# A change to a kernel

A Trainium2 kernel in raw Bass. Each change is traced through the code before it is run; then its result is given, and at the end why.

## The inputs

From the reference program:

~~~python
kernel_name = 'mk_decoder_postln_d1_seqx_r4_3c2bed'
~~~

The reference program's inputs, by name, type and shape:

~~~text
x: float32 [1, 2048, 256]
ctx_1024: float32 [1, 1601, 256]
L0_attn_W_in: float32 [256, 256]
L0_attn_b_in: float32 [256]
L0_attn_log_A: float32 [16, 16]
L0_attn_B_p: float32 [16, 16]
L0_attn_C_p: float32 [16, 16]
L0_attn_W_out: float32 [256, 256]
L0_attn_b_out: float32 [256]
L0_attn_gamma: float32 [256]
L0_attn_beta: float32 [256]
L0_xattn_Wq: float32 [256, 512]
L0_xattn_Wk: float32 [256, 512]
L0_xattn_Wv: float32 [256, 512]
L0_xattn_Wo: float32 [512, 256]
L0_xattn_bo: float32 [256]
L0_ffn_router_w: float32 [16, 256]
L0_ffn_gate_up_proj: float32 [16, 256, 512]
L0_ffn_down_proj: float32 [16, 256, 256]
L0_ffn_shared_gate_w: float32 [1024, 256]
L0_ffn_shared_up_w: float32 [1024, 256]
L0_ffn_shared_down_w: float32 [256, 1024]
~~~

## The kernel

This version passes the check below. Parts that the changes do not touch are left out, as marked.

~~~python
from contextlib import ExitStack
import concourse.bass as bass
from concourse import mybir
F32 = mybir.dt.float32
F32R = mybir.dt.float32r
I32 = mybir.dt.int32
ALU = mybir.AluOpType
ACT = mybir.ActivationFunctionType
AX = mybir.AxisListType
P = 128
S, D = 2048, 256
TILES = S // P
DK = D // P
KEYS = 1601
KEYS_PAD = 1602
KT = (KEYS + P - 1) // P
LAST = KEYS - (KT - 1) * P
HEADS, DH = 8, 64
HID = HEADS * DH
PAIRS = HEADS // 2
QC = 512
CHUNKS = S // QC
QT = QC // P
EPS = 1e-5
KC = [(0, 402), (402, 400), (802, 400), (1202, 400)]
def before_attention(nc, io, mem):
    K1, K2, V, ident = mem["K1"], mem["K2"], mem["V"], mem["ident"]
    with ExitStack() as ctx:
        def sb(name, shape, dt=F32):
            return ctx.enter_context(nc.sbuf_tensor(name, shape, dt))
        def sem(name):
            return ctx.enter_context(nc.semaphore(name))
# ... lines 33 to 41 left out
        cols = sb("cols", [P, 4, DK])
# ... lines 43 to 51 left out
        banks = [ctx.enter_context(nc.psum_tensor(f"bank_a{i}", [P, 512], F32)) for i in range(8)]
# ... lines 53 to 93 left out
        def _(sp):
            sp.dma_start(w_in[:], io["w_inT"].rearrange("(k p) n -> p k n", p=P)).then_inc(d_small, 16)
            sp.dma_start(cols[:], io["cols"]).then_inc(d_small, 16)
# ... lines 97 to 103 left out
            for i, n in enumerate(("b_out", "gamma", "beta", "bo")):
# ... lines 105 to 114 left out
            for g in range(G):
                sp.wait_ge(g_x1b, g + 1)
                sp.dma_start(io["x1b"].rearrange("(t p) n -> p t n", p=P)[:, 4 * g:4 * g + 4, :],
# ... lines 118 to 121 left out
        def _(pool):
# ... lines 123 to 132 left out
            def xb(g):
                pool.wait_ge(d_xring[g % 2], 16 * (g // 2 + 1))
                for t in range(4):
                    ins = pool.tensor_tensor(xring[:, g % 2, t], xring[:, g % 2, t], rows[:, 2, :], ALU.add)
                    ins.then_inc(g_xb, 1)
            def inverse(n, g, ready, done):
                pool.wait_ge(ready, 4 * (g + 1))
                link(pool.tensor_scalar(ve[:, n, 4 * g:4 * g + 4], mv[:, n, 4 * g:4 * g + 4, 1], EPS, None, ALU.add))
                pool.tensor_tensor(rstd[:, n, 4 * g:4 * g + 4], ve[:, n, 4 * g:4 * g + 4], mhalf[:], ALU.pow
                                   ).then_inc(done, 1)
            def x1b(g):
                pool.wait_ge(p_t, 4 * (g + 1))
                pool.wait_ge(v_x1, 4 * (g + 1))
                for t in range(4 * g, 4 * g + 4):
                    ins = pool.tensor_tensor(z[:, t, :], z[:, t, :], rows[:, 3, :], ALU.add)
# ... lines 148 to 150 left out
            for g in range(G + 2):
                if g < G:
                    inverse(0, g, v_mv1, g_rstd1)
                if 1 <= g <= G:
                    inverse(1, g - 1, v_mv2, g_rstd2)
                if g + 2 < G:
                    xb(g + 2)
                if g >= 2:
                    x1b(g - 2)
        @block.scalar
        def _(act):
            act.wait_ge(d_small, 16 * 8)
            act.activation(decay[:, 0], cols[:, 1], ACT.Exp).then_inc(a_exp, 1)
            act.wait_ge(prep, 3)
            for n in range(8):
                c, e = n // 2, n % 2
                act.wait_ge(p_in, n + 1)
                act.activation(state[:, e, c * 512:(c + 1) * 512], banks[n % 2][:], ACT.Identity,
                               bias=bB[:, e:e + 1], scale=cols[:, 2, e:e + 1]).then_inc(a_u, 1)
# ... lines 170 to 176 left out
            def value(n):
                rows_n = P if n < KT - 1 else LAST
                act.wait_ge(p_v, n + 1)
                act.activation(V[0:rows_n, n, :], banks[6 + n % 2][0:rows_n, :], ACT.Copy).then_inc(a_v, 1)
            def transposed(t):
# ... lines 182 to 184 left out
                act.activation(x1Tb[:, t % 2], banks[t % 2][:, 0:D].rearrange("p (k n) -> p k n", k=DK),
# ... lines 186 to 193 left out
        def _(dve):
# ... lines 195 to 201 left out
            dve.tensor_tensor(bB[:], cols[:, 0], cols[:, 2], ALU.mult).then_inc(prep, 1)
            dve.tensor_scalar(decay[:, 1], decay[:, 0], 1.0, None, ALU.add).then_inc(prep, 1)
            dve.wait_ge(prep, 2)
            dve.reciprocal(decay[:, 2], decay[:, 1]).then_inc(prep, 1)
            for k in range(DK):
                dve.tensor_scalar(w_out[:, k], w_out[:, k], cols[:, 3, k:k + 1], None, ALU.mult).then_inc(prep, 1)
            dve.wait_ge(prep, 3)
            for n in range(8):
# ... lines 210 to 214 left out
                dve.tensor_tensor_scan(u, decay[:, 2, e:e + 1].to_broadcast([P, 512]), u,
                                       state[:, e, c * 512 - 1:c * 512] if c else 0.0,
                                       ALU.mult, ALU.add).then_inc(v_scan, 1)
# ... lines 218 to 224 left out
            def norm_a(t):
                dve.wait_ge(p_out, t + 1)
                dve.tensor_tensor(z[:, t], banks[2 + t % 2][:, 0:D], rows[:, 0, :], ALU.add).then_inc(v_z, 1)
                dve.wait_ge(v_z, t + 1)
                link(dve.bn_stats(stats[:, t % 4, 0, :], z[:, t]))
                dve.bn_aggr(mv[:, 0, t], stats[:, t % 4, 0, :]).then_inc(v_mv1, 1)
            def norm_b(t):
# ... lines 232 to 234 left out
                link(dve.scalar_tensor_tensor(z[:, t], z[:, t], mv[:, 0, t, 0:1], rows[:, 1, :], ALU.subtract, ALU.mult))
                dve.scalar_tensor_tensor(z[:, t], z[:, t], rstd[:, 0, t:t + 1], xring[:, (t // 4) % 2, t % 4],
                                         ALU.mult, ALU.add).then_inc(v_b, 1)
                dve.wait_ge(v_b, t + 1)
                link(dve.bn_stats(stats[:, t % 4, 1, :], z[:, t]))
                dve.bn_aggr(mv[:, 1, t], stats[:, t % 4, 1, :]).then_inc(v_mv2, 1)
            def norm_c(t):
                if t % 4 == 0:
                    dve.wait_ge(g_rstd2, t // 4 + 1)
                dve.tensor_scalar(z[:, t], z[:, t], mv[:, 1, t, 0:1], rstd[:, 1, t:t + 1],
                                  ALU.subtract, ALU.mult).then_inc(v_x1, 1)
# ... lines 246 to 258 left out
        def _(pe):
            for n in range(8):
# ... lines 261 to 266 left out
                for k in range(DK):
                    mm = pe.matmul(banks[n % 2][:], w_in[:, k, e * P:(e + 1) * P], xT[:, k, c * 512:(c + 1) * 512],
                                   start=(k == 0), stop=(k == DK - 1))
                mm.then_inc(p_in, 1)
# ... lines 271 to 275 left out
            def out_proj(t):
# ... lines 277 to 279 left out
                for k in range(DK):
                    mm = pe.matmul(banks[2 + t % 2][:, 0:D], state[:, k, t * P:(t + 1) * P], w_out[:, k, :],
                                   start=(k == 0), stop=(k == DK - 1))
                mm.then_inc(p_out, 1)
            def key(n):
                p, j = kunits[n]
                k0, kn = KC[j]
                if n >= 2:
                    pe.wait_ge(v_klo, 2 * (n - 1))
                for k in range(DK):
                    mm = pe.matmul(banks[4 + n % 2][:, 0:kn], wk[:, k, p * P:(p + 1) * P], ctxT[:, k, k0:k0 + kn],
                                   start=(k == 0), stop=(k == DK - 1))
                mm.then_inc(p_k, 1)
            def val(n):
                rows_n = P if n < KT - 1 else LAST
                if n >= 2:
                    pe.wait_ge(a_v, n - 1)
                for k in range(DK):
                    mm = pe.matmul(banks[6 + n % 2][0:rows_n, :], ctxT[:, k, n * P:n * P + rows_n], wv[:, k, :],
                                   start=(k == 0), stop=(k == DK - 1))
                mm.then_inc(p_v, 1)
            def transpose(t):
                pe.wait_ge(v_x1, t + 1)
                if t >= 2:
                    pe.wait_ge(a_t, t - 1)
                for k in range(DK):
                    mm = pe.transpose(banks[t % 2][:, k * P:(k + 1) * P], z[:, t, k * P:(k + 1) * P], ident[:])
# ... lines 307 to 315 stand in the diff
    with ExitStack() as ctx:
        def sb(name, shape, dt=F32):
            return ctx.enter_context(nc.sbuf_tensor(name, shape, dt))
        def sem(name):
            return ctx.enter_context(nc.semaphore(name))
        wq = sb("wq", [P, DK, HID])
        wo = sb("wo", [P, PAIRS, D])
        x1T = sb("x1T", [P, DK, QC])
        x1 = sb("x1", [P, QT, D])
        Q1 = sb("Q1", [P, 2, 2, QC], F32R)
        Q2 = sb("Q2", [P, 2, 2, QC], F32R)
        probs = sb("probs", [P, RING, 2 * QC])
        accD = sb("accD", [P, 2 * QC])
        accG = sb("accG", [P, 2 * QC])
        ones = sb("ones", [P, DH])
        o_raw = sb("o_raw", [P, QC])
        rsum = sb("rsum", [P, QC])
        oT = sb("oT", [P, PAIRS, QC])
        mxp = sb("mxp", [P, 2, 2 * QT, len(KC)])
        nm = sb("nm", [P, 2, 2 * QT])
        mrow = sb("mrow", [2 * QT, 2, P], F32R)
        st6 = sb("st6", [P, QT, 6])
        mv3 = sb("mv3", [P, QT, 2])
        ve3 = sb("ve3", [P, QT])
        rstd3 = sb("rstd3", [P, QT])
        eps3 = sb("eps3", [P, QT])
        mhalf3 = sb("mhalf3", [P, QT])
        st = [ctx.enter_context(nc.psum_tensor(f"st{i}", [P, 2 * QC], F32)) for i in range(2)]
        av = ctx.enter_context(nc.psum_tensor("av", [P, QC], F32))
        misc = ctx.enter_context(nc.psum_tensor("misc", [P, QC], F32))
        mx = [ctx.enter_context(nc.psum_tensor(f"mx{i}", [P, QC], F32)) for i in range(2)]
        d_w, d_x1Tc, d_x1c, d_x2 = sem("d_w"), sem("d_x1Tc"), sem("d_x1c"), sem("d_x2")
        d_q2 = [sem(f"d_q2_{i}") for i in range(2)]
        d_m = [sem(f"d_m_{i}") for i in range(2)]
        p_q, a_hi, v_lo = sem("p_q"), sem("a_hi"), sem("v_lo")
        p_mx, v_mx, v_nm, p_mT, v_mT = sem("p_mx"), sem("v_mx"), sem("v_nm"), sem("p_mT"), sem("v_mT")
        p_qk = sem("p_qk")
        a_probs = sem("a_probs")
        p_pv = sem("p_pv")
# ... lines 355 to 373 stand in the diff
        @block.sync
        def _(sp):
            sp.dma_start(wq[:], io["wq"].rearrange("(k p) n -> p k n", p=P)).then_inc(d_w, 16)
            sp.dma_start(x1T[:], io["x1T"].rearrange("(k p) n -> p k n", p=P)[:, :, 0:QC]).then_inc(d_x1Tc, 16)
            sp.dma_start(wo[:], io["wo"].rearrange("(k p) n -> p k n", p=P)).then_inc(d_w, 16)
            sp.dma_start(x1[:], io["x1b"].rearrange("(t p) n -> p t n", p=P)[:, 0:QT, :]).then_inc(d_x1c, 16)
            def queries(F, par, n):
                sp.wait_ge(a_hi, (F + 1) * 2)
                sp.sem_inc(s_free, 1)
                if n:
                    sp.wait_ge(p_qk, SEED + (F - 1) * KT)
                sp.sem_inc(s_free, 1)
                sp.dma_start(Q2[0:DH, par].bitcast(F32), Q1[0:DH, par].bitcast(F32)).then_inc(d_q2[par], 16)
            def maxima(F, par):
                sp.wait_ge(v_mT, F + 1)
                sp.sem_inc(s_free, 1)
# ... lines 390 to 398 stand in the diff
                    if p == PAIRS - 2 and not last:
                        sp.wait_ge(p_q, (c + 1) * PAIRS)
                        sp.sem_inc(s_free, 1)
# ... lines 402 to 421 stand in the diff
            pool.memset(ones[:], 1.0).then_inc(g_ones, 1)
            pool.wait_ge(g_ones, 1)
            pool.memset(mhalf3[:], -0.5).then_inc(g_ones, 1)
# ... lines 425 to 433 stand in the diff
                            pool.wait_ge(p_sum, SEED + c * PAIRS + p)
                            pool.wait_ge(v_add, c * PAIRS + (p + 1))
                            so_far = accD
                        else:
# ... lines 438 to 451 stand in the diff
            act.sem_inc(a_av, SEED)
            def q_high(F, par, h, n):
                act.wait_ge(p_q, F + 1)
                if n and h == 0:
                    act.wait_ge(p_qk, SEED + (F - 1) * KT)
                act.activation(Q1[0:DH, par, h], mx[par][DH * h:DH * h + DH, :], ACT.Copy).then_inc(a_hi, 1)
            def exp(c, p, t):
                g = p * KT + t
                s, r = g % RING, rows_of(t)
                act.wait_ge(p_qk, SEED + c * PAIRS * KT + (g + 1))
                act.wait_ge(p_pv, c * PAIRS * KT + (g + 1))
                old = (t - RING) % KT
                if old < 2:
                    act.wait_ge(v_add, c * PAIRS + (p + 1))
                else:
                    since = p + (1 if t >= RING else 0)
                    act.wait_ge(g_add, c * PAIRS * G_ADDS + (since * G_ADDS + (old - 1)))
# ... lines 469 to 477 stand in the diff
                    if ahead:
                        q_high(F, parity(p), 0, True)
# ... lines 480 to 493 stand in the diff
                for h in range(2):
                    dve.wait_ge(a_hi, F * 2 + (h + 1))
                    ins = dve.tensor_tensor(Q1[DH:P, par, h], mx[par][DH * h:DH * h + DH, :],
# ... lines 497 to 567 stand in the diff
            for begun in (p_qk, p_sum, p_wo):
                pe.sem_inc(begun, SEED)
            def q_proj(pair, par):
                for k in range(DK):
                    mm = pe.matmul(mx[par][:], wq[:, k, pair * P:(pair + 1) * P], x1T[:, k, :],
                                   start=(k == 0), stop=(k == DK - 1))
                mm.then_inc(p_q, 1)
            def max_scores(F, pair, par, use, n):
                u, j = (n - 1) // len(KC), (n - 1) % len(KC)
                h, i = u // QT, u % QT
                k0, kn = KC[j]
                if n == 1:
                    pe.wait_ge(v_lo, F * 2 + 2)
                if use is not None:
                    pe.wait_ge(v_mx, use + (n - 1))
                elif n >= 2:
                    pe.wait_ge(v_mx, n - 1)
                pe.matmul(mx[(par + n) % 2][:, 0:kn], Q1[:, par, h, i * P:(i + 1) * P], K1[:, 2 * pair + h, k0:k0 + kn],
                          start=True, stop=True).then_inc(p_mx, 1)
            def max_transpose(c, p):
                pe.wait_ge(v_nm, c * PAIRS + (p + 1))
                pe.wait_ge(v_misc, SEED + max_use(c, p))
                pe.transpose(misc[0:2 * QT, 0:P], nm[:, p % 2], ident[:]).then_inc(p_mT, 1)
            def scores_1(c, p, t):
                g, r = p * KT + t, rows_of(t)
                pe.wait_ge(a_probs, c * PAIRS * KT + (g + 1))
                for h in range(2):
                    pe.matmul(st[g % 2][0:r, h * QC:(h + 1) * QC], K1[:, 2 * p + h, t * P:t * P + r], Q1[:, p % 2, h],
                              start=True, stop=False)
            def scores_2(c, p, t):
                g, r = p * KT + t, rows_of(t)
                par = p % 2
                if t == 0:
                    pe.wait_ge(d_q2[par], (c * 2 + (p // 2 + 1)) * 16)
                    pe.wait_ge(d_m[par], (c * 2 + (p // 2 + 1)) * 32)
                for h in range(2):
                    mm = pe.matmul(st[g % 2][0:r, h * QC:(h + 1) * QC], K2[0:DH + 1, 2 * p + h, t * P:t * P + r],
                                   Q2[0:DH + 1, par, h], start=False, stop=True)
                mm.then_inc(p_qk, 1)
            def values(c, p, t):
                g, r = p * KT + t, rows_of(t)
                pe.wait_ge(a_probs, c * PAIRS * KT + (g + 3))
                if t == 0:
                    pe.wait_ge(a_av, SEED + c * PAIRS + p)
                for h in range(2):
# ... lines 613 to 662 stand in the diff
                        next_piece()
                        scores_2(c, p, t)
# ... lines 665 to 682 stand in the diff
ETILES = TILES + EXPERTS - 1
GRID_REV, GRID_THR, GRID_J = 0, EXPERTS, EXPERTS + TILES
def route_and_share(nc, io, mem):
    base, pos, te, ident = mem["base"], mem["pos"], mem["te"], mem["ident2"]
    with ExitStack() as ctx:
        def sb(name, shape, dt=F32):
            return ctx.enter_context(nc.sbuf_tensor(name, shape, dt))
        def sem(name):
            return ctx.enter_context(nc.semaphore(name))
        x2 = sb("x2", [P, TILES, D])
        x2s = sb("x2s", [P, TILES, D])
        x2T = sb("x2T", [P, DK, S])
        wr = sb("wr", [P, DK, EXPERTS])
        wg = sb("wg", [P, DK, SF])
        wu = sb("wu", [P, DK, SF])
        wd = sb("wd", [P, FK, D])
        upper = sb("upper", [P, P])
        allone = sb("allone", [P, P])
        grid = sb("grid", [P, EXPERTS + TILES + 2 * TILES])
        zero = sb("zero", [P, 4, D])
        silu = sb("silu", [P, 2, 512])
        hT = sb("hT", [P, FK, 512])
        lg = sb("lg", [P, TILES, EXPERTS])
        top = sb("top", [P, TILES])
# ... lines 707 to 718 left out
        bt = [ctx.enter_context(nc.psum_tensor(f"bt{i}", [P, 512], F32)) for i in range(2)]
        bg = [ctx.enter_context(nc.psum_tensor(f"bg{i}", [P, 512], F32)) for i in range(2)]
        bu = [ctx.enter_context(nc.psum_tensor(f"bu{i}", [P, 512], F32)) for i in range(2)]
        br = ctx.enter_context(nc.psum_tensor("br", [P, 512], F32))
# ... lines 723 to 733 left out
        def _(sp):
            sp.dma_start(ident[:], io["ident"]).then_inc(d_r, 16)
            sp.dma_start(x2[:], io["x2"].rearrange("(t p) n -> p t n", p=P)).then_inc(d_x2i, 16)
# ... lines 737 to 748 left out
        def _(pool):
# ... lines 750 to 758 left out
            for t in range(TILES):
                pool.tensor_scalar(x2s[:, t], x2[:, t], esc[:, 2, t:t + 1], 0.0, ALU.mult, ALU.add).then_inc(g_x2s, 1)
            pool.wait_ge(v_pos, 1)
            pool.wait_ge(d_zero, 16 * 2 * TILES // 4)
            for t in range(TILES):
                pool.wait_ge(g_x2s, t + 1)
                pool.indirect_dma_start(io["sorted_x"][:, :], bass.IndirectOffsetOnAxis(pos[:, t:t + 1], 0),
                                        x2s[:, t, :], None).then_inc(d_scatter, 16)
        @block.scalar
        def _(act):
            for t in range(TILES):
                act.wait_ge(p_tr, t + 1)
                act.activation(x2T[:, :, t * P:(t + 1) * P], bt[t % 2][:, 0:D].rearrange("p (k n) -> p k n", k=DK),
# ... lines 772 to 781 left out
            with act.Fori(1, CHUNKS) as c:
                gates(c)
        @block.vector
        def _(dve):
# ... lines 786 to 794 left out
            def choose():
# ... lines 796 to 800 left out
                step(dve.tensor_tensor(work[:, 1], work[:, 0], by_expert(grid[:, GRID_REV:GRID_REV + EXPERTS]), ALU.mult))
# ... lines 802 to 805 left out
                dve.tensor_scalar(esc[:, 1], esc[:, 0], 1.0, None, ALU.add).then_inc(v_score, 1)
                dve.wait_ge(v_score, 1)
                dve.reciprocal(esc[:, 2], esc[:, 1]).then_inc(v_score, 1)
            def count():
                dve.wait_ge(p_px, 1)
                dve.wait_ge(g_zero, 4)
                for t in range(TILES):
                    step(dve.tensor_tensor(carry[:, t + 1], bp[:, 256 + t * EXPERTS:256 + (t + 1) * EXPERTS], carry[:, t],
                                           ALU.add))
            def place():
# ... lines 816 to 818 left out
                step(dve.tensor_reduce(nt[:], work[:, 0], AX.X, ALU.add))
                step(dve.tensor_tensor_scan(incl[:], onesr[:], nt[:], 0.0, ALU.mult, ALU.add))
                step(dve.tensor_tensor(off[:, 0], incl[:], nt[:], ALU.subtract))
                step(dve.tensor_scalar(off[:, 1], off[:, 0], float(P), None, ALU.mult))
                step(dve.tensor_tensor(work[:, 0], bp[:, 0:256].rearrange("p (t n) -> p t n", n=EXPERTS),
                                       carry[:, 0:TILES, :], ALU.add))
                step(dve.tensor_tensor(work[:, 1], work[:, 0], by_expert(off[:, 1]), ALU.add))
                step(dve.tensor_tensor(work[:, 0], work[:, 1], oneh[:], ALU.mult))
                step(dve.tensor_reduce(posf[:], work[:, 0], AX.X, ALU.add))
                dve.tensor_copy(pos[:], posf[:]).then_inc(v_pos, 1)
            def experts():
                tiles = grid[:, GRID_J:GRID_J + 2 * TILES].unsqueeze(2).to_broadcast([P, 2 * TILES, EXPERTS])
                step(dve.tensor_tensor(cmpj[:], by_expert(incl[:], 2 * TILES), tiles, ALU.is_le))
                step(dve.tensor_reduce(tef[:, 0], cmpj[:], AX.X, ALU.add))
                step(dve.tensor_scalar(tef[:, 1], tef[:, 0], float(EXPERTS - 1), None, ALU.min))
                step(dve.tensor_copy(te[:], tef[:, 1]))
            def hidden(c, f):
                dve.wait_ge(a_silu, c * FK + (f + 1))
                dve.tensor_tensor(hT[:, f], silu[:, f % 2], bu[f % 2][:], ALU.mult).then_inc(v_h, 1)
            def residual(c):
                for i in range(QT):
                    dve.wait_ge(p_dn, c * QT + (i + 1))
                    t = c * QT + i
                    b = base[:, t] if isinstance(t, int) else base[:, bass.ds(t, 1), :].squeeze(1)
                    xx = x2[:, t] if isinstance(t, int) else x2[:, bass.ds(t, 1), :].squeeze(1)
                    dve.tensor_tensor(b, bt[i % 2][:, 0:D], xx, ALU.add).then_inc(v_base, 1)
# ... lines 845 to 849 left out
            residual(0)
            with dve.Fori(1, CHUNKS) as c:
                for f in range(FK):
                    hidden(c, f)
                residual(c)
        @block.tensor
        def _(pe):
            pe.wait_ge(d_r, 64)
            pe.wait_ge(d_x2i, 16)
            def logits(t):
                pe.wait_ge(a_tr, t + 1)
                for k in range(DK):
                    mm = pe.matmul(br[:, t * EXPERTS:(t + 1) * EXPERTS], x2T[:, k, t * P:(t + 1) * P], wr[:, k, :],
                                   start=(k == 0), stop=(k == DK - 1))
                if t == TILES - 1:
                    mm.then_inc(p_lg, 1)
            for t in range(TILES):
                if t >= 2:
                    pe.wait_ge(a_tr, t - 1)
                for k in range(DK):
                    mm = pe.transpose(bt[t % 2][:, k * P:(k + 1) * P], x2[:, t, k * P:(k + 1) * P], ident[:])
                mm.then_inc(p_tr, 1)
# ... lines 872 to 875 left out
            def gate_up(c, f):
                cols = slice(c * 512, (c + 1) * 512) if isinstance(c, int) else bass.ds(c * 512, 512)
                if f >= 2 or not isinstance(c, int):
                    pe.wait_ge(v_h, c * FK + max(f - 1, 0))
                for w, bank in ((wg, bg), (wu, bu)):
                    for k in range(DK):
                        mm = pe.matmul(bank[f % 2][:], w[:, k, f * P:(f + 1) * P], x2T[:, k, cols],
                                       start=(k == 0), stop=(k == DK - 1))
                mm.then_inc(p_gu, 1)
            def down(c):
                pe.wait_ge(v_h, (c + 1) * FK)
                for i in range(QT):
                    if i >= 2 or not isinstance(c, int):
                        pe.wait_ge(v_base, c * QT + max(i - 1, 0))
                    for f in range(FK):
                        mm = pe.matmul(bt[i % 2][:, 0:D], hT[:, f, i * P:(i + 1) * P], wd[:, f, :],
                                       start=(f == 0), stop=(f == FK - 1))
                    mm.then_inc(p_dn, 1)
# ... lines 894 to 905 left out
            with pe.Fori(1, CHUNKS) as c:
# ... lines 907 to 909 left out
UNROLL = 3
def experts(nc, io, mem):
    base, pos, te, ident = mem["base"], mem["pos"], mem["te"], mem["ident2"]
    with ExitStack() as ctx:
        def sb(name, shape, dt=F32):
            return ctx.enter_context(nc.sbuf_tensor(name, shape, dt))
        def sem(name):
            return ctx.enter_context(nc.semaphore(name))
# ... lines 918 to 932 left out
        bx = ctx.enter_context(nc.psum_tensor("bx", [P, 512], F32))
        bgu = [ctx.enter_context(nc.psum_tensor(f"bgu{i}", [P, 512], F32)) for i in range(UNROLL)]
        bh = ctx.enter_context(nc.psum_tensor("bh", [P, 512], F32))
        by = [ctx.enter_context(nc.psum_tensor(f"by{i}", [P, 512], F32)) for i in range(UNROLL)]
# ... lines 937 to 950 left out
        def _(sp):
# ... lines 952 to 954 left out
            def load(j, r):
                e = sp.value_load(te[0:1, bass.ds(j, 1)], min_val=0, max_val=EXPERTS - 1)
                sp.dma_start(xs[:, r], xs_rows[:, bass.ds(j, 1), :].squeeze(1)).then_inc(d_xs[r], 16)
                sp.dma_start(wgu[:, r], gu_rows[:, bass.ds(e * DK, DK), :]).then_inc(d_wgu[r], 16)
                sp.dma_start(wdn[:, r], dn_rows[:, bass.ds(e * DK, DK), :]).then_inc(d_wdn[r], 16)
            for r in range(UNROLL):
                load(r, r)
            with sp.Fori(0, (ETILES - 1) // UNROLL - 1) as i:
                for r in range(UNROLL):
                    sp.wait_ge(p_y, i * UNROLL + (r + 1))
                    sp.sem_inc(s_turn, 1)
# ... lines 966 to 974 left out
        def _(pool):
# ... lines 976 to 980 left out
            def store(j, r):
                pool.wait_ge(v_y, j + 1)
                pool.sem_inc(g_c4, 1)
                pool.dma_start(y_rows[:, bass.ds(j, 1), :].squeeze(1), ysb[:, r]).then_inc(d_y[r], 16)
# ... lines 985 to 990 left out
            for t in range(TILES):
                pool.indirect_dma_start(yg[:, t, :], None, io["sorted_y"][:, :],
                                        bass.IndirectOffsetOnAxis(pos[:, t:t + 1], 0)).then_inc(d_yg[t // 4], 16)
            for g in range(4):
                pool.wait_ge(v_mv4, 4 * (g + 1))
                pool.tensor_tensor(ve4[:, 4 * g:4 * g + 4], mv4[:, 4 * g:4 * g + 4, 1], eps4[:], ALU.add).then_inc(g_l4, 1)
                pool.wait_ge(g_l4, g + 1)
                pool.tensor_tensor(rstd4[:, 4 * g:4 * g + 4], ve4[:, 4 * g:4 * g + 4], mhalf4[:], ALU.pow).then_inc(g_r4, 1)
        @block.scalar
        def _(act):
            def copy_x(j, r):
                act.wait_ge(p_x, j + 1)
                act.activation(xsT[:, r], bx[:, 0:D], ACT.Copy).then_inc(a_x, 1)
# ... lines 1004 to 1018 left out
        def _(dve):
            def product(j, r):
                dve.wait_ge(a_s, j + 1)
                dve.tensor_tensor(h[:, r], sil[:, r], bgu[r][:, FE:2 * FE], ALU.mult).then_inc(v_hh, 1)
# ... lines 1023 to 1025 left out
            def copy_y(j, r, stored):
# ... lines 1027 to 1029 left out
                dve.tensor_copy(ysb[:, r], by[r][:, 0:D]).then_inc(v_y, 1)
# ... lines 1031 to 1043 left out
            for t in range(TILES + 4):
                if t < TILES:
                    if t % 4 == 0:
                        dve.wait_ge(d_yg[t // 4], 64)
                    dve.tensor_tensor(base[:, t], base[:, t], yg[:, t], ALU.add).then_inc(v_f, 1)
                    dve.wait_ge(v_f, t + 1)
                    dve.bn_stats(st7[:, t], base[:, t]).then_inc(v_st4, 1)
                    dve.wait_ge(v_st4, t + 1)
                    dve.bn_aggr(mv4[:, t], st7[:, t]).then_inc(v_mv4, 1)
# ... lines 1053 to 1058 left out
        def _(pe):
            def transpose_x(j, r, landed):
# ... lines 1061 to 1063 left out
                for k in range(DK):
                    mm = pe.transpose(bx[:, k * P:(k + 1) * P], xs[:, r, k * P:(k + 1) * P], ident[:])
                mm.then_inc(p_x, 1)
            def gate_up(j, r, landed):
                pe.wait_ge(d_wgu[r], landed)
                pe.wait_ge(a_x, j + 1)
                for k in range(DK):
                    mm = pe.matmul(bgu[r][:], xsT[:, r, k * P:(k + 1) * P], wgu[:, r, k, :], start=(k == 0), stop=(k == DK - 1))
                mm.then_inc(p_e, 1)
            def transpose_h(j, r):
# ... lines 1074 to 1076 left out
                for k in range(DK):
                    mm = pe.transpose(bh[:, k * P:(k + 1) * P], h[:, r, k * P:(k + 1) * P], ident[:])
                mm.then_inc(p_h, 1)
            def down(j, r, landed):
# ... lines 1081 to 1084 left out
                for k in range(DK):
                    mm = pe.matmul(by[r][:, 0:D], hTt[:, r, k * P:(k + 1) * P], wdn[:, r, k, :], start=(k == 0), stop=(k == DK - 1))
                mm.then_inc(p_y, 1)
# ... lines 1088 to 1103 left out
            last = (ETILES - 1) // UNROLL - 1
# ... lines 1105 to 1108 left out
def program(nc, io, stages=3):
# ... lines 1110 to 1117 left out
    if stages > 2:
        with ExitStack() as ctx:
            mem = {"base": ctx.enter_context(nc.sbuf_tensor("base", [P, TILES, D], F32)),
                   "ident2": ctx.enter_context(nc.sbuf_tensor("ident2", [P, P], F32)),
                   "pos": ctx.enter_context(nc.sbuf_tensor("pos", [P, TILES], mybir.dt.uint32)),
                   "te": ctx.enter_context(nc.sbuf_tensor("te", [P, 2 * TILES], I32))}
# ... lines 1124 to 1148 left out
    io, arrays = {}, {}
# ... lines 1150 to 1152 left out
        io[name] = nc.dram_tensor("in_" + name, a.shape, mybir.dt.from_np(a.dtype), kind="ExternalInput").ap()
    for name, shape in _SCRATCH.items():
        io[name] = nc.dram_tensor("scratch_" + name, shape, F32, kind="Internal").ap()
# ... lines 1156 to 1159 left out
~~~

## The check

Each version is built for the chip and then run in the instruction-level simulator with its race detector on. The run must end, and the outputs must be finite and agree with the reference within bounds. A version can fail by a data race, a semaphore race, a deadlock, NaN or inf, wrong values, a read of memory that it has not written, or a refusal by the build. The simulator fills memory that was never written with NaN and refuses most reads of bytes that still belong to an earlier tile.

## Change 1, to the kernel above

~~~diff
--- before.py
+++ after.py
@@ -307,9 +307,12 @@
                 mm.then_inc(p_t, 1)
             order(key, val, transpose, out_proj)
 STEP_MX = 1 + 2 * QT * len(KC)
-CHUNK_MX = PAIRS * STEP_MX + 2
+CHUNK_MISC = 2 * PAIRS + 2
 G_ADDS = KT - 2
 SEED = 1
+DIVIDE_AFTER = (4, 7, 10, 13)
+OUTPUT_AT = (6, 9)
+RESIDUAL_AFTER = [3 * (t - 1) for t in OUTPUT_AT]
 RING = 4
 def attention(nc, io, mem):
     K1, K2, V, ident = mem["K1"], mem["K2"], mem["V"], mem["ident"]
@@ -355,19 +358,19 @@
         v_add, g_add = sem("v_add"), sem("g_add")
         a_av, p_sum, v_misc, v_o = sem("a_av"), sem("p_sum"), sem("v_misc"), sem("v_o")
         p_wo, v_r, v_mv3, g_rs3, v_x2 = sem("p_wo"), sem("v_r"), sem("v_mv3"), sem("g_rs3"), sem("v_x2")
+        v_rsum = sem("v_rsum")
         v_stats = sem("v_stats")
         s_free = sem("s_free")
         v_link3, g_link3, g_ones = sem("v_link3"), sem("g_link3"), sem("g_ones")
         def rows_of(t):
             return P if t < KT - 1 else LAST
-        def mx_use(c, p, j):
-            return c * CHUNK_MX + STEP_MX * (p + 1) + j
-        def out_use(c, last):
-            return c * CHUNK_MX + STEP_MX * (PAIRS if last else PAIRS + 1)
         def max_use(c, p):
-            return c * 2 * PAIRS + max(2 * p - 1, 0)
+            return c * CHUNK_MISC + (2 * p + 2 if p else 0)
         def sum_use(c, p):
-            return c * 2 * PAIRS + min(2 * p + 2, 2 * PAIRS - 1)
+            return c * CHUNK_MISC + (2 * p + 5 if p < PAIRS - 1 else CHUNK_MISC + 1)
+        def out_use(c, a):
+            return (c + 1) * CHUNK_MISC + 2 + a
+        LAST_SUM_USE = CHUNKS * CHUNK_MISC
         def parity(p):
             return (p + 1) % 2
         block = ctx.enter_context(nc.Block())
@@ -390,9 +393,16 @@
                 for h in range(2):
                     sp.dma_start(Q2[DH:DH + 1, par, h, :].bitcast(F32), mrow[QT * h:QT * h + QT, par, :].bitcast(F32)
                                  ).then_inc(d_m[par], 16)
-            def chunk(c, last):
+            def store(c):
+                sp.wait_ge(v_x2, (c + 1) * QT)
+                sp.sem_inc(s_free, 1)
+                sp.dma_start(io["x2"].rearrange("(t p) n -> p t n", p=P)[:, bass.ds(c * QT, QT), :], x1[:]).then_inc(d_x2, 16)
+                sp.sem_inc(s_free, 1)
+            def chunk(c, first, last):
                 for p in range(PAIRS):
                     F = c * PAIRS + (p + 1)
+                    if p == 1 and not first:
+                        store(c - 1)
                     maxima(c * PAIRS + p, p % 2)
                     if not (last and p == PAIRS - 1):
                         queries(F, parity(p), True)
@@ -402,20 +412,18 @@
                         sp.sem_inc(s_free, 1)
                         sp.dma_start(x1T[:], io["x1T"].rearrange("(k p) n -> p k n", p=P)[:, :, bass.ds((c + 1) * QC, QC)]
                                      ).then_inc(d_x1Tc, 16)
-                sp.wait_ge(v_x2, (c + 1) * QT)
-                sp.sem_inc(s_free, 1)
-                sp.dma_start(io["x2"].rearrange("(t p) n -> p t n", p=P)[:, bass.ds(c * QT, QT), :], x1[:]).then_inc(d_x2, 16)
-                sp.sem_inc(s_free, 1)
-                sp.wait_ge(d_x2, (c + 1) * 16)
-                sp.sem_inc(s_free, 1)
-                if not last:
-                    sp.sem_inc(s_free, 1)
-                    sp.dma_start(x1[:], io["x1b"].rearrange("(t p) n -> p t n", p=P)[:, bass.ds((c + 1) * QT, QT), :]
-                                 ).then_inc(d_x1c, 16)
+                    if p == 1 and not first:
+                        sp.wait_ge(d_x2, c * 16)
+                        sp.sem_inc(s_free, 1)
+                        sp.dma_start(x1[:], io["x1b"].rearrange("(t p) n -> p t n", p=P)[:, bass.ds(c * QT, QT), :]
+                                     ).then_inc(d_x1c, 16)
             queries(0, 0, False)
-            with sp.Fori(0, CHUNKS - 1) as c:
-                chunk(c, False)
-            chunk(CHUNKS - 1, True)
+            chunk(0, True, False)
+            with sp.Fori(1, CHUNKS - 1) as c:
+                chunk(c, False, False)
+            chunk(CHUNKS - 1, False, True)
+            store(CHUNKS - 1)
+            sp.wait_ge(d_x2, CHUNKS * 16)
         @block.gpsimd
         def _(pool):
             pool.sem_inc(g_add, G_ADDS)
@@ -425,9 +433,17 @@
             pool.wait_ge(g_ones, 2)
             pool.memset(eps3[:], EPS).then_inc(g_ones, 1)
             pool.wait_ge(g_ones, 3)
-            def chunk(c):
+            def inverse(c):
+                pool.wait_ge(v_mv3, (c + 1) * QT)
+                pool.tensor_tensor(ve3[:], mv3[:, :, 1], eps3[:], ALU.add).then_inc(g_link3, 1)
+                pool.wait_ge(g_link3, c + 1)
+                pool.tensor_tensor(rstd3[:], ve3[:], mhalf3[:], ALU.pow).then_inc(g_rs3, 1)
+                pool.wait_ge(g_rs3, c + 1)
+            def chunk(c, first):
                 for p in range(PAIRS):
                     for n, t in enumerate(range(2, KT)):
+                        if p == 0 and t == KT - 1 and not first:
+                            inverse(c - 1)
                         r = rows_of(t)
                         pool.wait_ge(a_probs, (c * PAIRS + p) * KT + (2 + t + 1))
                         if n == 0:
@@ -438,14 +454,10 @@
                             so_far = accG
                             pool.wait_ge(g_add, (c * PAIRS + p) * G_ADDS + (G_ADDS + n))
                         pool.tensor_tensor(accG[0:r], so_far[0:r], probs[0:r, (p * KT + t) % RING], ALU.add).then_inc(g_add, 1)
-                pool.wait_ge(g_add, (c * PAIRS + PAIRS) * G_ADDS + G_ADDS)
-                pool.wait_ge(v_mv3, (c + 1) * QT)
-                pool.tensor_tensor(ve3[:], mv3[:, :, 1], eps3[:], ALU.add).then_inc(g_link3, 1)
-                pool.wait_ge(g_link3, c + 1)
-                pool.tensor_tensor(rstd3[:], ve3[:], mhalf3[:], ALU.pow).then_inc(g_rs3, 1)
-                pool.wait_ge(g_rs3, c + 1)
-            with pool.Fori(0, CHUNKS) as c:
-                chunk(c)
+            chunk(0, True)
+            with pool.Fori(1, CHUNKS) as c:
+                chunk(c, False)
+            inverse(CHUNKS - 1)
         @block.scalar
         def _(act):
             act.sem_inc(a_probs, 2)
@@ -469,9 +481,9 @@
                 act.activation(probs[0:r, s], st[g % 2][0:r, :], ACT.Exp, scale=DH ** -0.5).then_inc(a_probs, 1)
             def copy_av(c, p):
                 act.wait_ge(p_pv, (c * PAIRS + (p + 1)) * KT + RING)
-                act.wait_ge(v_o, SEED + c * PAIRS + p)
+                act.wait_ge(v_o, SEED + (c * PAIRS + p) * QT)
                 act.activation(o_raw[:], av[:], ACT.Copy).then_inc(a_av, 1)
-            def chunk(c, last):
+            def chunk(c, first, last):
                 for p in range(PAIRS):
                     ahead = not (last and p == PAIRS - 1)
                     F = c * PAIRS + (p + 1)
@@ -480,14 +492,17 @@
                         q_high(F, parity(p), 1, True)
                     if p > 0:
                         copy_av(c, p - 1)
+                    elif not first:
+                        copy_av(c - 1, PAIRS - 1)
                     for t in range(KT):
                         exp(c, p, t)
-                copy_av(c, PAIRS - 1)
             for h in range(2):
                 q_high(0, 0, h, False)
-            with act.Fori(0, CHUNKS - 1) as c:
-                chunk(c, False)
-            chunk(CHUNKS - 1, True)
+            chunk(0, True, False)
+            with act.Fori(1, CHUNKS - 1) as c:
+                chunk(c, False, False)
+            chunk(CHUNKS - 1, False, True)
+            copy_av(CHUNKS - 1, PAIRS - 1)
         @block.vector
         def _(dve):
             def q_low(F, par):
@@ -497,71 +512,95 @@
                                             Q1[0:DH, par, h].bitcast(F32), ALU.subtract).then_inc(v_lo, 1)
                 dve.wait_ge(v_lo, F * 2 + 2)
                 dve.sem_inc(v_mx, 1)
-            def piece_maxima(F, use, par):
+            def piece_maxima(F, par, between):
                 for u in range(2 * QT):
                     for j, (k0, kn) in enumerate(KC):
                         n = len(KC) * u + j + 1
                         dve.wait_ge(p_mx, F * (STEP_MX - 1) + n)
                         dve.tensor_reduce(mxp[:, par, u, j:j + 1], mx[(par + n) % 2][:, 0:kn], AX.X, ALU.max
                                           ).then_inc(v_mx, 1)
-                dve.wait_ge(v_mx, use + STEP_MX)
+                        if n in between:
+                            between[n]()
+                dve.wait_ge(v_mx, F * STEP_MX + STEP_MX)
                 dve.tensor_reduce(nm[:, par], mxp[:, par], AX.X, ALU.max, negate=True).then_inc(v_nm, 1)
             def max_row(F, par):
                 dve.wait_ge(p_mT, F + 1)
                 dve.tensor_copy(mrow[:, par], misc[0:2 * QT, 0:P]).then_inc(v_mT, 1)
                 dve.wait_ge(v_mT, F + 1)
                 dve.sem_inc(v_misc, 1)
-            def divide(c, p):
+            def divide(c, p, i):
                 S0 = c * PAIRS + p
-                dve.wait_ge(p_sum, SEED + S0 + 1)
-                dve.wait_ge(v_o, SEED + S0)
-                dve.reciprocal(rsum[:], misc[:]).then_inc(v_misc, 1)
-                dve.wait_ge(v_misc, SEED + sum_use(c, p) + 1)
-                dve.wait_ge(a_av, SEED + S0 + 1)
-                if p == 0:
-                    dve.wait_ge(p_wo, SEED + c * QT)
-                dve.tensor_tensor(oT[:, p], o_raw[:], rsum[:], ALU.mult).then_inc(v_o, 1)
-            def chunk(c, last):
-                for p in range(PAIRS):
-                    ahead = not (last and p == PAIRS - 1)
-                    F = c * PAIRS + (p + 1)
-                    max_row(c * PAIRS + p, p % 2)
-                    if ahead:
-                        q_low(F, parity(p))
-                    dve.wait_ge(a_probs, (c * PAIRS + p) * KT + 4)
-                    dve.wait_ge(g_add, (c * PAIRS + p) * G_ADDS + 1)
-                    dve.tensor_tensor(accD[:], probs[:, (p * KT) % RING], probs[:, (p * KT + 1) % RING], ALU.add
-                                      ).then_inc(v_add, 1)
-                    if p > 0:
-                        divide(c, p - 1)
-                    if ahead:
-                        piece_maxima(F, mx_use(c, p, 0), parity(p))
-                divide(c, PAIRS - 1)
-                for i in range(QT):
-                    if i % 2 == 0:
-                        dve.wait_ge(p_wo, SEED + c * QT + (i + 2))
-                    if i == 0:
-                        dve.wait_ge(d_x1c, (c + 1) * 16)
-                    bank = mx[(out_use(0, last) + i // 2) % 2]
-                    dve.tensor_tensor(x1[:, i], bank[:, (i % 2) * D:(i % 2 + 1) * D], x1[:, i], ALU.add).then_inc(v_r, 1)
-                    dve.wait_ge(v_r, c * QT + (i + 1))
-                    if i % 2:
-                        dve.sem_inc(v_mx, 1)
-                    dve.bn_stats(st6[:, i], x1[:, i]).then_inc(v_link3, 1)
-                    dve.wait_ge(v_link3, c * QT + (i + 1))
-                    dve.sem_inc(v_stats, 1)
-                    dve.bn_aggr(mv3[:, i], st6[:, i]).then_inc(v_mv3, 1)
+                if i == 0:
+                    dve.wait_ge(p_sum, SEED + S0 + 1)
+                    dve.wait_ge(v_o, SEED + S0 * QT)
+                cols = slice(i * P, (i + 1) * P)
+                dve.reciprocal(rsum[:, cols], misc[:, cols]).then_inc(v_rsum, 1)
+                dve.wait_ge(v_rsum, S0 * QT + (i + 1))
+                if i == QT - 1:
+                    dve.sem_inc(v_misc, 1)
+                if i == 0:
+                    dve.wait_ge(a_av, SEED + S0 + 1)
+                    if p == 0:
+                        dve.wait_ge(p_wo, SEED + c * QT)
+                dve.tensor_tensor(oT[:, p, cols], o_raw[:, cols], rsum[:, cols], ALU.mult).then_inc(v_o, 1)
+            def residual(c, i, bank):
+                dve.wait_ge(p_wo, SEED + c * QT + (i + 2 - i % 2))
+                if i == 0:
+                    dve.wait_ge(d_x1c, (c + 1) * 16)
+                dve.tensor_tensor(x1[:, i], bank[:, (i % 2) * D:(i % 2 + 1) * D], x1[:, i], ALU.add).then_inc(v_r, 1)
+                dve.wait_ge(v_r, c * QT + (i + 1))
+                if i % 2:
+                    dve.sem_inc(v_misc, 1)
+                dve.bn_stats(st6[:, i], x1[:, i]).then_inc(v_link3, 1)
+                dve.wait_ge(v_link3, c * QT + (i + 1))
+                dve.sem_inc(v_stats, 1)
+                dve.bn_aggr(mv3[:, i], st6[:, i]).then_inc(v_mv3, 1)
+            def norm(c):
                 dve.wait_ge(g_rs3, c + 1)
                 for i in range(QT):
                     dve.tensor_scalar(x1[:, i], x1[:, i], mv3[:, i, 0:1], rstd3[:, i:i + 1], ALU.subtract, ALU.mult
                                       ).then_inc(v_x2, 1)
+            def first_sum(c, p):
+                dve.wait_ge(a_probs, (c * PAIRS + p) * KT + 4)
+                dve.wait_ge(g_add, (c * PAIRS + p) * G_ADDS + 1)
+                dve.tensor_tensor(accD[:], probs[:, (p * KT) % RING], probs[:, (p * KT + 1) % RING], ALU.add
+                                  ).then_inc(v_add, 1)
+            def chunk(c, first, last):
+                for p in range(PAIRS):
+                    ahead = not (last and p == PAIRS - 1)
+                    F = c * PAIRS + (p + 1)
+                    between = {1: lambda: first_sum(c, p)}
+                    if p or not first:
+                        before = (c, p - 1) if p else (c - 1, PAIRS - 1)
+                        for i, n in enumerate(DIVIDE_AFTER):
+                            between[n] = lambda i=i: divide(*before, i)
+                    if p == 0 and not first:
+                        for i, n in enumerate(RESIDUAL_AFTER):
+                            between[n] = lambda i=i: (residual(c - 1, 2 * i, misc), residual(c - 1, 2 * i + 1, misc))
+                    max_row(c * PAIRS + p, p % 2)
+                    if p == 0 and first:
+                        dve.sem_inc(v_misc, 3)
+                    if ahead:
+                        q_low(F, parity(p))
+                        piece_maxima(F, parity(p), between)
+                    else:
+                        for n in sorted(between):
+                            between[n]()
+                    if p == 0 and not first:
+                        norm(c - 1)
             dve.sem_inc(v_o, SEED)
             dve.sem_inc(v_misc, SEED)
             q_low(0, 0)
-            piece_maxima(0, 0, 0)
-            with dve.Fori(0, CHUNKS - 1) as c:
-                chunk(c, False)
-            chunk(CHUNKS - 1, True)
+            piece_maxima(0, 0, {})
+            chunk(0, True, False)
+            with dve.Fori(1, CHUNKS - 1) as c:
+                chunk(c, False, False)
+            chunk(CHUNKS - 1, False, True)
+            for i in range(QT):
+                divide(CHUNKS - 1, PAIRS - 1, i)
+            for i in range(QT):
+                residual(CHUNKS - 1, i, mx[i // 2])
+            norm(CHUNKS - 1)
         @block.tensor
         def _(pe):
             pe.sem_inc(p_pv, RING)
@@ -613,50 +652,59 @@
                     mm = pe.matmul(av[h * DH:(h + 1) * DH, :], V[0:r, t, (2 * p + h) * DH:(2 * p + h + 1) * DH],
                                    probs[0:r, g % RING, h * QC:(h + 1) * QC], start=(t == 0), stop=(t == KT - 1))
                 mm.then_inc(p_pv, 1)
-            def sums(c, p):
+            def sums(c, p, use):
                 S0 = c * PAIRS + p
                 pe.wait_ge(g_add, (S0 + 2) * G_ADDS)
-                pe.wait_ge(v_misc, SEED + sum_use(c, p))
+                pe.wait_ge(v_misc, SEED + use)
                 for h in range(2):
                     mm = pe.matmul(misc[h * DH:(h + 1) * DH, :], ones[:], accG[:, h * QC:(h + 1) * QC], start=True, stop=True)
                 mm.then_inc(p_sum, 1)
-            def output(c, last):
-                for end in (False, True):
-                    pe.wait_ge(v_o, SEED + c * PAIRS + (PAIRS if end else PAIRS - 1))
-                    for i in range(QT):
-                        use = out_use(c, last) + i // 2
-                        bank = mx[(out_use(0, last) + i // 2) % 2]
-                        if not end and i % 2 == 0:
-                            pe.wait_ge(v_mx, use - 1)
-                        for p in ((PAIRS - 1,) if end else range(PAIRS - 1)):
-                            mm = pe.matmul(bank[:, (i % 2) * D:(i % 2 + 1) * D], oT[:, p, i * P:(i + 1) * P], wo[:, p, :],
-                                           start=(p == 0 and i % 2 == 0), stop=end, skip_group_check=True)
-                        if end:
-                            mm.then_inc(p_wo, 1)
-            def chunk(c, last):
+            def output(c, a):
+                pe.wait_ge(v_misc, SEED + out_use(c, a))
+                pe.wait_ge(v_o, SEED + (c * PAIRS + PAIRS) * QT)
+                for i in (2 * a, 2 * a + 1):
+                    for p in range(PAIRS):
+                        mm = pe.matmul(misc[:, (i % 2) * D:(i % 2 + 1) * D], oT[:, p, i * P:(i + 1) * P], wo[:, p, :],
+                                       start=(p == 0), stop=(p == PAIRS - 1))
+                    mm.then_inc(p_wo, 1)
+            def last_output(end):
+                steps = CHUNKS * PAIRS
+                if not end:
+                    pe.wait_ge(v_o, SEED + (steps - 1) * QT)
+                    pe.wait_ge(v_mx, steps * STEP_MX)
+                for i in range(QT):
+                    if end:
+                        pe.wait_ge(v_o, SEED + (steps - 1) * QT + (i + 1))
+                    for p in ((PAIRS - 1,) if end else range(PAIRS - 1)):
+                        mm = pe.matmul(mx[i // 2][:, (i % 2) * D:(i % 2 + 1) * D], oT[:, p, i * P:(i + 1) * P], wo[:, p, :],
+                                       start=(p == 0 and i % 2 == 0), stop=end, skip_group_check=True)
+                    if end:
+                        mm.then_inc(p_wo, 1)
+            def chunk(c, first, last):
                 for p in range(PAIRS):
                     ahead = not (last and p == PAIRS - 1)
                     F, pair, par = c * PAIRS + (p + 1), (p + 1) % PAIRS, parity(p)
-                    use = mx_use(c, p, 0)
+                    before = (c, p - 1) if p else None if first else (c - 1, PAIRS - 1)
+                    use = F * STEP_MX
                     done = [0]
                     def next_piece():
                         done[0] += 1
                         if ahead and done[0] < STEP_MX:
                             max_scores(F, pair, par, use, done[0])
                     scores_1(c, p, 0)
+                    max_transpose(c, p)
                     scores_1(c, p, 1)
-                    max_transpose(c, p)
                     if ahead:
                         pe.wait_ge(v_mx, use - 1)
                         if pair == 0:
                             pe.wait_ge(d_x1Tc, (c + 2) * 16)
                         q_proj(pair, par)
-                    if p > 0:
-                        values(c, p - 1, KT - 1)
+                    if before:
+                        values(*before, KT - 1)
                     scores_2(c, p, 0)
                     scores_2(c, p, 1)
-                    if p > 0:
-                        sums(c, p - 1)
+                    if before:
+                        sums(*before, sum_use(*before))
                     values(c, p, 0)
                     for t in range(2, KT):
                         scores_1(c, p, t)
@@ -665,18 +713,22 @@
                         next_piece()
                         values(c, p, t - 1)
                         next_piece()
-                values(c, PAIRS - 1, KT - 1)
-                sums(c, PAIRS - 1)
-                output(c, last)
+                        if p == 0 and not first and t in OUTPUT_AT:
+                            output(c - 1, OUTPUT_AT.index(t))
             pe.wait_ge(d_w, 32)
             pe.wait_ge(d_x1Tc, 16)
             pe.wait_ge(g_ones, 1)
             q_proj(0, 0)
             for n in range(1, STEP_MX):
                 max_scores(0, 0, 0, None, n)
-            with pe.Fori(0, CHUNKS - 1) as c:
-                chunk(c, False)
-            chunk(CHUNKS - 1, True)
+            chunk(0, True, False)
+            with pe.Fori(1, CHUNKS - 1) as c:
+                chunk(c, False, False)
+            chunk(CHUNKS - 1, False, True)
+            values(CHUNKS - 1, PAIRS - 1, KT - 1)
+            last_output(False)
+            sums(CHUNKS - 1, PAIRS - 1, LAST_SUM_USE)
+            last_output(True)
 EXPERTS, FE = 16, 256
 SF = 1024
 FK = SF // P
~~~

### Trace

1. Hunks in order.
- Constants: `CHUNK_MX` goes. `CHUNK_MISC = 10`, `DIVIDE_AFTER`, `OUTPUT_AT` and `RESIDUAL_AFTER = [15, 24]` arrive.
- Semaphore `v_rsum` is added; the use formulas for PSUM `misc` are rewritten.
- sync: the x2 store and the x1 load move to step p=1 of the next chunk. Chunk 0 is peeled and loops run over c=1,2.
- gpsimd: `inverse(c-1)` runs before the t=12 add of p=0.
- scalar: `copy_av(c-1, 3)` moves to p=0 of the next chunk; the `v_o` count is scaled by QT.
- vector: `divide` splits into four column slices; divides, residuals and `first_sum` run between the maxima; `norm` follows p=0.
- tensor: `max_transpose` precedes `scores_1(c,p,1)`; the tail values, sums and output move to the next chunk; output uses `misc`, except the final one, which uses `mx`.

2. Constants: KT=13, LAST=65, STEP_MX=33, G_ADDS=11. Each t from 2 to 12 calls `next_piece()` three times, so 33 calls cover 32 pieces. After t=6, 15 pieces are issued; after t=9, 24. These match `RESIDUAL_AFTER`.

3. `v_misc`, less SEED, within chunk c. `max_row(0)` gives 10c+1, the divide of (c-1,3) gives +2, the residual pairs give +3 and +4. Then `max_row(1)` 5, divide 6, `max_row(2)` 7, divide 8, `max_row(3)` 9, divide 10. Chunk 0 replaces three of these with `dve.sem_inc(v_misc, 3)`, reaching 4.
- `max_use`: 0, 4, 6, 8, correct.
- `sum_use`: 5, 7, 9, and 11 for p=3, which is 10(c+1)+1 of the next chunk, correct.
- `out_use(c-1, a)`: 10c+2 and 10c+3, correct.
- `LAST_SUM_USE` = 40, reached by divide (3,2), correct.

All increments of `v_misc` are now `sem_inc` on one engine. Each follows a wait on the instruction that read the bank (`v_mT`, `v_rsum` or `v_r`), so the sequencer-only increment cannot run ahead of the read, the hazard for which the Trainium skill's PSUM page warns about increments on non-engine instructions. The waits can be met only by the intended uses.

4. Does `mx` still alternate safely? Each F adds 1 (`q_low`) plus 32 to `v_mx`. `F * STEP_MX` is therefore the count before F. Piece n reuses the bank of piece n-2, whose reduce gives F*33+n-1, exactly `use + (n - 1)`. Piece 1 uses the bank of the previous F's piece 32, count F*33. `q_proj` waits for `use - 1`, the previous piece 31 on the same bank. For F=0 the branch waits for n-1, the same formula. The final wait in `piece_maxima`, F*33+33, covers all reduces before `mxp` is read. The last output waits for 16*33=528, all F from 0 to 15. The `mx` accounting holds.

5. Can the vector insertions deadlock?
- `first_sum` runs after reduce 1. Piece 1 follows `scores_1(c,p,2)`, which needs exp 0; exp 0 to 3 do not need the new `v_add`. Exp 1 needs `scores_2(c,p,1)`, already issued. Exp 4 needs `v_add` S+1, and nothing before it in `first_sum` needs exp 4. Piece 3 needs reduce 1 only, and piece 4 needs reduce 2, which follows `first_sum`.
- Divides at 4, 7, 10, 13 need `p_sum` from sums issued before t=2, and `a_av` from `copy_av`, placed before exp 0. `copy_av` needs `p_pv` from `values(*before, 12)`, issued after `q_proj`, and `v_o` from divides of the step before.
- PE at t=6 waits for the divide after reduce 13, with 15 pieces issued. The vector engine waits for output 0 only after reduce 15. Output 1 at t=9 waits for the first residual pair. No cycle appears.

6. Chunk end on gpsimd: `inverse(c-1)` waits for `v_mv3` 4c, given by the residual after piece 24. Pool has done t=2..11 by then. Exp 12 needs the t=8 add; the next step's exp 0 needs t=9. Neither needs the t=12 add. `norm(c-1)` waits for `g_rs3` c after `v_nm` was issued, while pool needs only exp 11. PE's remaining work at t=10..12 needs reduces the vector engine has finished. The removed `g_add` wait at the chunk end is replaced by `p_sum` on the next n=0, since `sums` waits for `(S0 + 2) * G_ADDS`, all adds of S0.

7. Sliced divide. `v_o` rises 4 per step. `copy_av` waits for `SEED + (c*PAIRS+p)*QT`, so all earlier reads of `o_raw` are done. `rsum` slices are disjoint, and the i=0 `v_o` wait orders the next step's overwrite. The read after write on `rsum` has its `v_rsum` wait, S0*4+i+1. For `oT`, divide (c,0) in step p=1 waits for `p_wo` SEED+4c, and output (c-1) runs in p=0 of chunk c. `p_wo` is met exactly: residual i waits for 2, 2, 4, 4.

8. Output groups in `misc`. For each i the four pairs run consecutively with `start=(p == 0)`. The odd i clears the bank's bits, but the even group is finished and data survives, as the Trainium skill's PSUM page states. The final output keeps groups open across i=0,1 of one bank: only i even, p=0 starts, and the odd i's first matmul finds cleared bits and overwrites its own columns. `last_output(True)` adds pair 3 with `v_o` SEED+60+i+1. That is right.

9. `x1` lifecycle. Residual(0) runs in chunk 1 on the initial load, count 16. `norm(0)` gives `v_x2` 4; `store(0)` at p=1 waits for it; the load of tile rows 4..7 waits for `d_x2` 16 and raises `d_x1c` to 32. Residual(1) in chunk 2 waits for 32. Through this chain, overwrites of `x1`, `st6`, `mv3` and `rstd3` are ordered after `norm`. The last store waits for 16 and then 64. The sync engine's block in `store` at p=1 holds nothing that p=0 needs, since `maxima(4c)` and `queries(4c+1)` precede it.

10. `av` and the moved transpose. `values(c,p,0)` waits for `a_av` SEED+S, given by `copy_av` of S-1 even across the chunk edge, since ACT runs it before exp 0. For the moved `max_transpose`, `v_nm` S+1 comes from the previous step and `v_misc` is tabled in step 3; its bank differs from the open `st` groups. No wait is needed from the skipped `scores_1(c,p,1)`.

11. Build. The new slices of `misc`, `rsum` and `oT` stay on the vector engine, fp32, partition start 0. The `c - 1` values are affine expressions of the loop variable, non-negative for c≥1. Lambdas over `p` and `before` are called within their own iteration, and `i=i` is bound. Register capacity for more wait expressions cannot be settled from the printed lines.

12. Weighing: every count agrees, on first, middle and last chunks, and no wait cycle was found. The riskiest new access is PE's output into `misc` between divides and maxima rows, closed by `pe.wait_ge(v_misc, SEED + out_use(c, a))`. The forecast is that the version passes.

Verdict before the run: it passes the check (chance of passing: 88 in 100).

### Result

The version passed the check.

## Why change 1 passed

A near version failed with a data race:

~~~text
PsumBankConflict: PSUM bank conflict (core 0): DVE READ(misc) and the earlier PE WRITE(misc) both use PSUM bank 5, partitions 0-31, and nothing orders them: the earlier instruction is PE instruction #707 and engine DVE is only synchronized with PE instructions through #703.
Prior Instruction I-5323 :  PE Matmult out=[dt.float32@misc_set+256:[[512, 128], [1, 256]]] in=[dt.float32@wo_set+768:[[1024, 128], [1, 256]], dt.float32@oT_set+1664:[[2048, 128], [1, 128]]] start_tensor_calc=False stop_tensor_calc=True tile_size=(128, 128) tile_position=(0, 0)  update:S[p_wo]++1
[cut]
~~~

From that version to this one:

~~~diff
--- before.py
+++ after.py
@@ -312,6 +312,6 @@
 SEED = 1
 DIVIDE_AFTER = (4, 7, 10, 13)
-RESIDUAL_AFTER = (17, 24)
-OUTPUT_AT = (7, 10)
+OUTPUT_AT = (6, 9)
+RESIDUAL_AFTER = [3 * (t - 1) for t in OUTPUT_AT]
 RING = 4
 def attention(nc, io, mem):
@@ -545,5 +545,5 @@
                 dve.tensor_tensor(oT[:, p, cols], o_raw[:, cols], rsum[:, cols], ALU.mult).then_inc(v_o, 1)
             def residual(c, i, bank):
-                dve.wait_ge(p_wo, SEED + c * QT + (i + 1))
+                dve.wait_ge(p_wo, SEED + c * QT + (i + 2 - i % 2))
                 if i == 0:
                     dve.wait_ge(d_x1c, (c + 1) * 16)
~~~

The easiest place to break is `misc`, which holds two output tiles in one PSUM bank. Tile i takes columns `(i % 2) * D:(i % 2 + 1) * D`. In `output(c, a)`, PE issues four matmuls for the even tile, increments `p_wo`, then issues four for the odd tile without waiting for the vector engine.

`dve.wait_ge(p_wo, SEED + c * QT + (i + 2 - i % 2))` makes the even residual wait until both tiles are written.

The near version waited for `(i + 1)`, so residual 0 needed only the first increment. In its message, `misc_set+256` is the odd half. `oT_set+1664` is 3*512+128, hence pair 3, tile 1. PE #707 is therefore the last of tile 1's four matmuls, and #703 the last of tile 0's. The DVE read is likely residual 0, since its instruction is cut.

The deciding rule is that two engines need order per bank, even on disjoint columns. It comes from the message and from the Trainium skill's PSUM page, which adds that such overlap raises a hardware error on the chip.

The other direction is closed by `pe.wait_ge(v_misc, SEED + out_use(c, a))`, with the `v_misc` increment placed only after the odd residual's `v_r` wait.

The trace in hindsight. The forecast was right. Step 7 holds the deciding count, "residual i waits for 2, 2, 4, 4", but uses it only as bookkeeping. It never says that residual 0 would otherwise read the bank during tile 1's matmuls, and step 12 names only the PE-side wait as riskiest.

Step 3 is false in "Each follows a wait on the instruction that read the bank": `dve.sem_inc(v_misc, SEED)` follows no such wait; it precedes every use of `misc`, so it does no harm. Step 11 is false in that the new slices of `misc` "stay on the vector engine": PE's `output` now writes `misc[:, (i % 2) * D:(i % 2 + 1) * D]`, the very write that the near version's message names.

The other counts recount correctly: 33 calls, 15 and 24 pieces, 528, 40. The pass settles step 11's doubt over registers for the builder.

To carry over. When output tiles of two matmul groups share a PSUM bank and quadrant and the reader is moved to run beside the writer, check that the first tile's read waits for the last write to that bank that the writer issues without waiting for the reader, not just for its own columns.
